# A change to a kernel

A Trainium2 kernel in raw Bass. Each change is traced through the code before it is run; then its result is given, and at the end why.

## The inputs

The reference program's inputs, by name, type and shape:

~~~text
L0_attn_x: float32 [16, 512, 128]
L0_attn_W_in: float32 [128, 512]
L0_attn_W_xp: float32 [256, 129]
L0_attn_W_B: float32 [64, 256]
L0_attn_W_C: float32 [64, 256]
L0_attn_W_out: float32 [256, 128]
L0_attn_D: float32 [256]
L0_attn_A_log: float32 []
L0_ffn_Wg: float32 [8, 128]
L0_ffn_ln_scale: float32 [8, 128]
L0_ffn_ln_bias: float32 [8, 128]
L0_ffn_W1: float32 [8, 128, 32]
L0_ffn_b1: float32 [8, 32]
L0_ffn_W2: float32 [8, 32, 128]
L0_ffn_b2: float32 [8, 128]
L1_attn_Wq: float32 [1024, 128]
L1_attn_Wk: float32 [1024, 128]
L1_attn_Wv: float32 [128, 128]
L1_attn_Wdl: float32 [192, 128]
L1_attn_Wdt: float32 [16, 128]
L1_attn_Wout: float32 [128, 128]
L1_attn_A_log: float32 [16]
L1_attn_dt_bias: float32 [16]
L1_attn_Lp: float32 [16, 12]
L1_attn_ln_g: float32 [128]
L1_attn_ln_b: float32 [128]
L1_ffn_wf: float32 [128, 128]
L1_ffn_uf: float32 [128, 128]
L1_ffn_bf: float32 [128]
L1_ffn_wi: float32 [128, 128]
L1_ffn_ui: float32 [128, 128]
L1_ffn_bi: float32 [128]
L1_ffn_wc: float32 [128, 128]
L1_ffn_uc: float32 [128, 128]
L1_ffn_bc: float32 [128]
L1_ffn_wo: float32 [128, 128]
L1_ffn_uo: float32 [128, 128]
L1_ffn_bo: float32 [128]
L1_ffn_in_c: float32 [128]
~~~

## The kernel

This version passes the check below. Parts that the changes do not touch are left out, as marked.

~~~python
import numpy as np
B, T, D = 16, 512, 128
TILES = T // 128
INNER, STATE = 256, 64
E, HID = 8, 32
H, HS, HD = 16, 64, 8
LEVELS = 10
CHUNK = 32
NODES = 32
EPS = 1e-5
BIG = 1e30
def _weight_columns():
# ... lines 13 to 31 left out
def build(nc, x, weights, consts, out):
# ... lines 33 to 39 left out
    with ExitStack() as ctx:
        def sb(name, cols, dt=fp32, rows=128):
            return ctx.enter_context(nc.sbuf_tensor(name, [rows, cols], dt))
# ... lines 43 to 49 left out
        def w(name, a=0, b=None, rows=128):
            at, width = wat[name]
            t = W if at < kept else gx
            at -= 0 if at < kept else kept
            return t[0:rows, at + a:at + (width if b is None else b)]
        def k(name, a=0, b=None, rows=128):
            at, width = cat[name]
            return K[0:rows, at + a:at + (width if b is None else b)]
# ... lines 58 to 66 left out
        expert_b = sb("expert_b", E * HID, bf16, 32)
# ... lines 68 to 71 left out
        mv0 = sb("mv0", TILES * 2)
        sm0 = sb("sm0", 8 * TILES)
# ... lines 74 to 76 left out
        xhT = sb("xhT", T)
        sp0 = sb("sp0", T)
        decay0 = sb("decay0", T)
# ... lines 80 to 87 left out
        mask_b = sb("mask_b", T, bf16, 32)
        oh_b = sb("oh_b", T, bf16, 32)
# ... lines 90 to 96 stand in the diff
        vdw = sb("vdw", TILES * VDW)
        lam = sb("lam", TILES * 160)
        dts = sb("dts", 10 * 64)
        cgC = sb("cgC", T, fp32, 16)
        cgt = sb("cgt", 64)
# ... lines 102 to 106 left out
        pair = sb("pair", TILES * 512)
        nodesT = sb("nodesT", TILES * 512)
        self_lam = sb("self_lam", TILES * 512)
        vp = sb("vp", 2048)
        nodes = vp
        vbd = sb("vbd", TILES * 512)
# ... lines 113 to 119 stand in the diff
        c2 = sb("c2", T)
        hx_dram = nc.dram_tensor("hx_scratch", (B, 128, T), fp32, kind="Internal").ap()
        res_dram = nc.dram_tensor("res_scratch", (B, 128, T), fp32, kind="Internal").ap()
        res = sb("res", T)
        WQ, WK = w("Wq"), w("Wk")
        P0 = [psum(f"p0_{n}") for n in range(3)]
        P1 = [psum(f"p1_{n}") for n in range(5)]
        names = """loaded folded setup_ps setup_ev setup_done
# ... lines 128 to 132 left out
            st1_ready mv1_ready ln1_ready r1_ready xn1_ready x1T_ps x1T_ready vdw_ps vdw_ready hx_stored
            lam_steps lam_ready dt_in dt_act dt_steps g_ready gT_ps cgC_ready cgT_ps cgt_ready cgc_ps
            lev_diff lev_neg e4_ready alpha_steps beta_ready vp_ready r_ps r_copied m_ps m_copied
# ... lines 136 to 142 stand in the diff
            return not (isinstance(i, int) and i == 0 and n == 0)
        def tile(t, n, width=128):
            return t[:, n * width:(n + 1) * width]
        def view(ap, spec, **sizes):
            return ap.rearrange(spec, **sizes)
        def spread(ap, shape):
            return ap.broadcast_to(shape)
# ... lines 150 to 159 left out
        def _(sp):
# ... lines 161 to 179 left out
            def stages(i, j):
                if j is not None:
                    load_x(j)
                if i is not None:
                    store_hx(i)
                    store_res(i)
            def after():
# ... lines 187 to 204 left out
        def _(pe):
            def before():
# ... lines 207 to 228 left out
                for g in range(4):
                    for n, (lhs, rhs) in enumerate(((WQ, WK), (WK, WQ))):
                        bank = (P1[3], P1[4])[n] if g % 2 == 0 else (P0[2], P0[1])[n]
# ... lines 232 to 240 left out
            def turn_x(j):
# ... lines 242 to 247 left out
                if later(j):
                    pe.wait_ge(R["g1_ready"], j)
# ... lines 250 to 253 left out
            def logits(j):
                if later(j):
                    pe.wait_ge(R["x1_ready"], j)
                pe.wait_ge(R["xnT_ready"], j + 1)
                pe.matmul(P0[2][0:32, :], w("WgT"), xnT[:, :], start=True, stop=True).then_inc(R["logit_ps"], 1)
                pe.matmul(P0[0][:, :], Mdelta[:, :], xnT[:, :], start=True, stop=True).then_inc(R["delta_ps"], 1)
# ... lines 260 to 282 stand in the diff
                    pe.wait_ge(R[name], j + 1)
                for n in range(TILES):
                    o, t = tile(P0[2], n), slice(128 * n, 128 * n + 128)
                    pe.matmul(o, y[:, t], w("Wout0", 0, D), start=True, stop=False)
                    pe.matmul(o, y[:, 128 * n + T:128 * n + T + 128], w("Wout0", D), start=False, stop=False)
                    pe.matmul(o, gelu[:, t], w("W2", 0, D), start=False, stop=False)
# ... lines 289 to 315 stand in the diff
                pe.wait_ge(R["gx_copied"], 16 * i + 13)
                pe.wait_ge(R["g_ready"], i + 1)
# ... lines 318 to 321 left out
            def sums_to_tokens(i):
                pe.wait_ge(R["loaded"], 48)
# ... lines 324 to 334 left out
            def left_halves(i):
                pe.wait_ge(R["vp_ready"], i + 1)
                for n in range(TILES):
# ... lines 338 to 341 left out
                    bank = P1[(3 + n) % 5]
# ... lines 343 to 347 left out
                    pe.matmul(bank[:, 0:cols], tile(xn1, n), vp[:, at:at + cols], start=True, stop=True)\
                        .then_inc(R["r_ps"], 1)
            def node_matrices(i):
                pe.wait_ge(R["r_copied"], 4 * i + 4)
                pe.wait_ge(R["lev_diff"], i + 1)
                for g in range(4):
                    bank = P1[(2 + g) % 5]
                    for a in range(4):
                        h = 4 * g + a
                        mm = pe.matmul(bank[:, 120 * a:120 * a + 120], tile(GT, h),
                                       view(rs[:, 0:1920], "p (n c) -> p n c", c=128)[:, :, HD * h:HD * h + HD],
                                       start=True, stop=True)
# ... lines 360 to 366 stand in the diff
                for c in range(4):
                    mm = pe.matmul(P1[1][32 * c:32 * c + 32, :], x1T[:, 128 * n + 32 * c:128 * n + 32 * c + 32],
                                   view(gx[:, :], "p (h t) -> p h t", h=H)[:, :, 128 * n + 32 * c:128 * n + 32 * c + 32],
# ... lines 370 to 375 stand in the diff
                    pe.wait_ge(R["dlam_ready"], 4 * i + n)
                pe.matmul(P1[2][:, :], k("left"), tile(nodesT, n, 512), start=True, stop=False)
# ... lines 378 to 384 stand in the diff
                for c in range(2):
                    pe.matmul(bank[64 * c:64 * c + 64, 0:128], x1T[:, 128 * n + 64 * c:128 * n + 64 * c + 64],
                              node(4 * n + c), start=True, stop=True)
                full = [4 * n + 2] + [[], [3], [7], [11, 7]][n]
                for a, m in enumerate(full):
# ... lines 390 to 397 stand in the diff
                    at = 512 * n + 128 * g
# ... lines 399 to 405 stand in the diff
                    mm = pe.matmul(P1[4][32 * c:32 * c + 32, 0:128], k("sum_heads"),
# ... lines 407 to 458 stand in the diff
                for n in range(TILES):
                    mm = pe.matmul(tile(P1[0], n), tile(c2, n), w("uo"), start=True, stop=True)
                mm.then_inc(R["cp_ps"], 1)
            schedule(pe, stages, before, after)
        @block.scalar
        def _(act):
            def logs():
                act.preload_act_table_set("natural_log_exp_and_others")
            def gelus():
                act.preload_act_table_set("gelu_and_others")
            def before():
# ... lines 470 to 478 left out
                act.activation(Mdelta[:, :], P1[1][:, 0:128], ACT.Copy).then_inc(R["setup_ev"], 1)
                act.wait_ge(R["setup_ps"], 4)
                act.activation(MB[:, :], P1[2][:, 0:256], ACT.Copy).then_inc(R["setup_ev"], 1)
                act.activation(MC[:, :], P1[2][:, 256:512], ACT.Copy).then_inc(R["setup_ev"], 1)
                act.mul(w("uo"), w("uo"), 0.5).then_inc(R["setup_ev"], 1)
                for g in range(4):
                    for n, dst in enumerate((G, GT)):
                        bank = (P1[3], P1[4])[n] if g % 2 == 0 else (P0[2], P0[1])[n]
                        act.wait_ge(R["setup_ps"], 5 + 2 * g + n)
                        act.activation(tile(dst, g, 512), bank[:, :], ACT.Copy, scale=HS ** -0.5)\
                            .then_inc(R["setup_ev"], 1)
                act.wait_ge(R["setup_ev"], 14)
# ... lines 491 to 502 stand in the diff
                if later(j):
                    act.wait_ge(R["z1_ps"], j)
                act.wait_ge(R["xnT_ps"], j + 1)
                act.activation(xnT[:, :], P0[0][:, :], ACT.Copy).then_inc(R["xnT_ready"], 1)
                if later(j):
                    act.wait_ge(R["u1_ps"], j)
                act.wait_ge(R["xhT_ps"], j + 1)
                act.activation(xhT[:, :], P0[1][:, :], ACT.Copy).then_inc(R["xhT_ready"], 1)
            def delta(j):
# ... lines 512 to 521 left out
            def xi_copy(j):
                if later(j):
                    act.wait_ge(R["yd1_ready"], j)
                for q, bank in ((0, 1), (1, 2)):
                    act.wait_ge(R[f"xi{q}_ps"], j + 1)
                    act.activation(tile(xi, q, T), P0[bank][:, :], ACT.Copy).then_inc(R[f"xi{q}_ready"], 1)
            def gates0(j):
                for q, bank in ((0, 1), (1, 2)):
                    if later(j):
                        act.wait_ge(R[f"y{q}_ready"], j)
                    act.wait_ge(R[f"z{q}_ps"], j + 1)
                    act.activation(tile(th, q, T), P0[bank][:, :], ACT.Tanh, scale=0.5).then_inc(R[f"th{q}_ready"], 1)
                if later(j):
                    act.wait_ge(R["out0_ps"], j)
                for q in range(2):
# ... lines 537 to 551 stand in the diff
                if later(i):
                    act.wait_ge(R["vbd_ready"], 4 * i)
                if later(i):
                    act.wait_ge(R["vp_ready"], i)
                if later(i):
# ... lines 557 to 563 stand in the diff
                        if later(i):
                            act.wait_ge(R["s_ps"], 4 * i)
                    act.wait_ge(R["gx_ps"], 16 * i + h + 1)
                    act.activation(tile(gx, h, T), P1[h % 5][:, :], ACT.Copy).then_inc(R["gx_copied"], 1)
            def gate_logs(i):
                act.wait_ge(R["dt_in"], i + 1)
                act.activation(dts[:, 64:128], dts[:, 0:64], ACT.Abs).then_inc(R["dt_act"], 1)
                act.wait_ge(R["dt_act"], 3 * i + 1)
                act.activation(dts[:, 128:192], dts[:, 64:128], ACT.Exp, scale=-1.0).then_inc(R["dt_act"], 1)
                act.wait_ge(R["dt_act"], 3 * i + 2)
                act.activation(dts[:, 192:256], dts[:, 128:192], ACT.Ln, bias=1.0).then_inc(R["dt_act"], 1)
            def lam_logs(i):
# ... lines 576 to 589 left out
            def level_decay(i):
                act.wait_ge(R["lev_neg"], i + 1)
                act.activation(e4[:, :], lev[:, :], ACT.Exp).then_inc(R["e4_ready"], 1)
            def pair_decay(i):
                act.wait_ge(R["diff_min"], i + 1)
                act.activation(pair[:, :], pair[:, :], ACT.Exp).then_inc(R["decay_ready"], 1)
            def left_halves(i):
                if later(i):
                    act.wait_ge(R["m_ps"], 4 * i)
                for n in range(TILES):
                    cols = 384 if n == 3 else 512
                    act.wait_ge(R["r_ps"], 4 * i + n + 1)
                    act.activation(rs[:, 512 * n:512 * n + cols], P1[(3 + n) % 5][:, 0:cols], ACT.Copy)\
                        .then_inc(R["r_copied"], 1)
            def node_matrices(i):
                if later(i):
                    act.wait_ge(R["lev_ps"], 4 * i)
                for g in range(4):
                    act.wait_ge(R["m_ps"], 4 * i + g + 1)
                    src = view(P1[(2 + g) % 5][:, 0:480], "p (a n e) -> p a n e", a=4, e=HD)
                    dst = view(ms[:, 0:1920], "p (n g a e) -> p g a n e", g=4, a=4, e=HD)[:, g]
                    for a in range(4):
                        cp = act.activation(dst[:, a], src[:, a], ACT.Copy)
                    cp.then_inc(R["m_copied"], 1)
            def project_out(i):
                act.wait_ge(R["ytT_ps"], i + 1)
                act.activation(ytT[:, :], P1[1][:, :], ACT.Copy).then_inc(R["ytT_ready"], 1)
            def recurrence(i):
# ... lines 618 to 659 stand in the diff
            def before():
                dve.wait_ge(R["loaded"], 48)
# ... lines 662 to 686 left out
                step(dve.tensor_scalar(w("gates_c"), w("gates_c"), 0.5, None, ALU.mult))
                step(dve.tensor_scalar(w("gate_b", 0, 2), w("gate_b", 0, 2), 0.5, None, ALU.mult))
# ... lines 689 to 693 left out
            def stats(src, st, mv, st_ready, mv_ready, i):
                for n in range(TILES):
                    last = dve.bn_stats(st[:, 6 * n:6 * n + 6], tile(src, n))
                last.then_inc(R[st_ready], 1)
                dve.wait_ge(R["loaded"], 48)
                dve.wait_ge(R[st_ready], i + 1)
                for n in range(TILES):
                    last = dve.bn_aggr(mv[:, 2 * n:2 * n + 2], st[:, 6 * n:6 * n + 6])
                last.then_inc(R[mv_ready], 1)
            def normalise(dst, src, mv, r):
                for n in range(TILES):
                    last = dve.tensor_scalar(tile(dst, n), tile(src, n), mv[:, 2 * n:2 * n + 1], r[:, n:n + 1],
                                             ALU.subtract, ALU.mult)
                return last
            def norm0(j):
# ... lines 709 to 753 left out
            def delta(j):
                dve.wait_ge(R["sp0_steps"], 3 * j + 3)
                if later(j):
                    dve.wait_ge(R["h1_ready"], j)
                dve.scalar_tensor_tensor(decay0[:, :], P0[0][:, :], 0.0, sp0[:, :], ALU.max, ALU.add)\
                    .then_inc(R["delta_ready"], 1)
# ... lines 760 to 781 left out
            def gates0(j):
# ... lines 783 to 791 left out
            def sum0(j):
                dve.wait_ge(R["out0_ps"], j + 1)
                if later(j):
                    dve.wait_ge(R["res_init"], j)
                dve.tensor_tensor(x1[:, :], P0[2][:, :], xin[:, :], ALU.add).then_inc(R["x1_ready"], 1)
            def norm1(i):
                dve.wait_ge(R["x1_ready"], i + 1)
# ... lines 799 to 806 stand in the diff
                c = lambda n: dts[:, 64 * n:64 * n + 64]
                heads = lambda ap: view(ap, "p (k h) -> p k h", k=TILES)
                dve.wait_ge(R["vdw_ready"], 4 * i + 4)
                dve.tensor_tensor(heads(c(0)), view(vdw[:, :], "p (k c) -> p k c", k=TILES)[:, :, 288:304],
                                  spread(w("dtb").unsqueeze(1), [128, TILES, H]), ALU.add).then_inc(R["dt_in"], 1)
                dve.wait_ge(R["dt_act"], 3 * i + 2)
                dve.tensor_scalar(c(4), c(2), 1.0, 1.0, ALU.add, ALU.subtract).then_inc(R["dt_steps"], 1)
                dve.wait_ge(R["dt_act"], 3 * i + 3)
                dve.wait_ge(R["dt_steps"], 6 * i + 1)
                dve.scalar_tensor_tensor(c(5), c(4), 0.0, c(4), ALU.is_equal, ALU.add).then_inc(R["dt_steps"], 1)
# ... lines 817 to 833 left out
            def node_rows(i):
# ... lines 835 to 849 left out
                if later(i):
                    dve.wait_ge(R["c_ready"], i)
                dve.transpose(nodesT[:, :], nodes[:, :]).then_inc(R["nodesT_ready"], 1)
            def sums(i):
                dve.wait_ge(R["gT_ps"], i + 1)
                dve.tensor_tensor_scan(cgC[:, :], ones[:, :], P1[1][0:16, :], 0.0, ALU.mult, ALU.add)\
                    .then_inc(R["cgC_ready"], 1)
                dve.wait_ge(R["cgT_ps"], i + 1)
# ... lines 858 to 868 stand in the diff
                dve.tensor_tensor(view(lev[:, 0:128], "p (a m) -> p a m", a=2), view(P[:, 64:192], "p (a m) -> p a m", a=2),
                                  spread(cgt[:, :].unsqueeze(1), [128, 2, 64]), ALU.subtract)
# ... lines 871 to 873 left out
                dve.tensor_tensor(view(lev[:, 192:256], "p (a h) -> p a h", a=TILES),
                                  spread(P[:, 224:240].unsqueeze(1), [128, TILES, H]),
                                  view(cgt[:, :], "p (a h) -> p a h", a=TILES), ALU.subtract).then_inc(R["lev_diff"], 1)
# ... lines 877 to 888 left out
                e = view(e4[:, :], "p (l k h) -> p k l h", l=4, k=TILES)
                if later(i):
# ... lines 891 to 900 stand in the diff
                dve.tensor_tensor(tile(pair, n, 512), tile(pair, n, 512), P1[2][:, :], ALU.mult)\
                    .then_inc(R["dlam_ready"], 1)
                dve.wait_ge(R["s_ps"], 4 * i + n + 1)
                dve.wait_ge(R["dlam_ready"], 4 * i + n + 1)
                dve.tensor_tensor(tile(pair, n, 512), tile(pair, n, 512), P1[1][:, :], ALU.mult)\
                    .then_inc(R["w_ready"], 1)
            def level_sum(i, n):
                dve.wait_ge(R["lev_ps"], 4 * i + n + 1)
# ... lines 909 to 920 left out
            def own_heads(i, n):
                dve.wait_ge(R["y1_ps"], 4 * i + n + 1)
                if later(i, n // 2):
                    dve.wait_ge(R["y2_ps"], 4 * i + n - 1)
                dve.tensor_tensor(view(tile(ym, n % 2, 512), "p (m a e) -> p m a e", m=16, a=4),
                                  view(P1[3][:, :], "p (m a e) -> p m a e", m=16, a=4),
                                  spread(k("own_head").unsqueeze(1).unsqueeze(3), [128, 16, 4, HD]), ALU.mult)\
                    .then_inc(R["ym_ready"], 1)
            def tile_sum(i, n):
                dve.wait_ge(R["y2_ps"], 4 * i + n + 1)
                dve.wait_ge(R["levsum_ready"], 4 * i + n + 1)
                if n == 0:
                    if later(i):
                        dve.wait_ge(R["ytT_ps"], i)
                dve.tensor_tensor(tile(yt, n), lvs[:, :], P1[4][:, 0:128], ALU.add).then_inc(R["yt_ready"], 1)
            def norm2(i):
# ... lines 937 to 947 stand in the diff
                    dve.wait_ge(R["c_ready"], i)
                dve.scalar_tensor_tensor(tf[:, :], tf[:, :], 1.0, c2[:, :], ALU.add, ALU.mult).then_inc(R["fa_ready"], 1)
                dve.wait_ge(R["tg_ready"], i + 1)
                dve.wait_ge(R["ti_ready"], i + 1)
                dve.scalar_tensor_tensor(ti[:, :], ti[:, :], 1.0, tg[:, :], ALU.add, ALU.mult).then_inc(R["ib_ready"], 1)
                dve.wait_ge(R["fa_ready"], i + 1)
                dve.wait_ge(R["ib_ready"], i + 1)
                dve.wait_ge(R["g_ps"], i + 1)
# ... lines 956 to 986 stand in the diff
                                  spread(w("bo").unsqueeze(1), [128, TILES, D]), ALU.add).then_inc(R["cp_ready"], 1)
                dve.wait_ge(R["cp_ready"], 1)
                def add_tanh(b):
                    dve.wait_ge(R["fin_tanh"], b + 1)
                    t = tile(y, b % 2, T)
                    dve.tensor_tensor(t, t, tile(gelu, b % 2, T), ALU.add).then_inc(R["fin_add"], 1)
                for b in range(B):
                    dve.wait_ge(R[f"fin_loaded{b % 2}"], 32 * (b // 2 + 1))
                    t = tile(gelu, b % 2, T)
                    dve.tensor_tensor(t, t, xi[:, 0:T], ALU.add).then_inc(R["fin_sum"], 1)
                    if b >= 1:
                        add_tanh(b - 1)
                add_tanh(B - 1)
# ... lines 1000 to 1026 stand in the diff
                    bt = view(beta[:, 80 * n:80 * n + 80], "p (s h) -> p s h", h=H)
                    for slot, count in runs:
                        last = pool.tensor_tensor(view(vp[:, at:at + 128 * count], "p (s h e) -> p s h e", s=count, e=HD),
                                                  spread(v.unsqueeze(1), [128, count, H, HD]),
                                                  spread(bt[:, slot:slot + count].unsqueeze(3), [128, count, H, HD]),
# ... lines 1032 to 1050 stand in the diff
    return a.reshape(n, rows, -1).transpose(1, 0, 2).reshape(rows, -1)
def _pack(columns, parts):
# ... lines 1053 to 1141 left out
~~~

## The check

Each version is built for the chip and then run in the instruction-level simulator with its race detector on. The run must end, and the outputs must be finite and agree with the reference within bounds. A version can fail by a data race, a semaphore race, a deadlock, NaN or inf, wrong values, a read of memory that it has not written, or a refusal by the build. The simulator fills memory that was never written with NaN and refuses most reads of bytes that still belong to an earlier tile. The race detector takes semaphore waits and drains, with what follows from them, as order. Queue order serves between TensorE's matmuls and transposes, except in the row-tile case below; on another engine it does not order a compute instruction's write after an earlier compute instruction's read, whatever the distance. It also counts as data races, when nothing orders them, two engines on one PSUM bank and 32-partition quadrant, reads included; two matmuls from different row tiles of one tiling mode into one bank and quadrant; and two Pool instructions in which different Q7 cores both read or both write the same 16 partitions, the cores being counted from each operand's start partition. A wait on an engine's compute instruction covers its earlier compute instructions. Most reads of SBUF or PSUM bytes last written under another tensor's name are refused, padding included.

## Change 1, to the kernel above

~~~diff
--- before.py
+++ after.py
@@ -90,7 +90,11 @@
         x1 = sb("x1", T)
         st1 = sb("st1", TILES * 6)
         mv1 = sb("mv1", TILES * 2)
-        sm1 = sb("sm1", 4 * TILES)
+        sm1 = sb("sm1", 2 * TILES)
+        st2 = sb("st2", TILES * 6)
+        mv2 = sb("mv2", TILES * 2)
+        sm2 = sb("sm2", 2 * TILES)
+        skip = sb("skip", T)
         xn1 = sb("xn1", T)
         x1T = sb("x1T", T)
         VDW = 432
@@ -113,7 +117,7 @@
         rs = sb("rs", 2048)
         ms = sb("ms", 2048)
         yt, ytT, ob = rs[:, 0:T], rs[:, T:2 * T], rs[:, 2 * T:3 * T]
-        tf, ti, tg = nodesT[:, 0:T], nodesT[:, T:2 * T], nodesT[:, 2 * T:3 * T]
+        tf, ti, tg = sp0, decay0, rs[:, 3 * T:4 * T]
         ym = sb("ym", 2 * 512)
         lv = sb("lv", 512)
         lvs = sb("lvs", 128)
@@ -136,7 +140,7 @@
             gx_ps gx_copied cgrow_ready diff_ready diff_min decay_ready nodes_ready nodesT_ready self_ready
             s_ps lam_ps dlam_ready w_ready vbd_ready y1_ps ym_ready y2_ps lev_ps lev_ready levsum_ready
             yt_ready ytT_ps ytT_ready wo_ps ob_ready st2_ready mv2_ready ln2_ready r2_ready n_ready
-            res_init ng_ready res_ready res_stored f_ps i_ps g_ps tf_ready ti_ready tg_ready fa_ready ib_ready c_ready
+            res_init skip_ready ng_ready res_ready res_stored f_ps i_ps g_ps tf_ready ti_ready tg_ready fa_ready ib_ready c_ready
             cp_ps cp_ready fin_loaded0 fin_loaded1 fin_sum fin_tanh fin_add fin_stored""".split()
         R = {n: sem(n) for n in names}
         def later(i, n=0):
@@ -260,23 +264,34 @@
             def project(j, bank, free, value, lhs, done):
                 pe.wait_ge(R[free], value)
                 pe.matmul(P0[bank][:, :], lhs, xnT[:, :], start=True, stop=True).then_inc(R[done], 1)
-            def scan_in(j):
+            def scan_xb(j):
                 project(j, 1, "xhT_ready", j + 1, w("Win", 0, 128), "xi0_ps")
                 project(j, 2, "top1_steps", 7 * j + 1, w("Win", 128, 256), "xi1_ps")
                 project(j, 0, "delta_ready", j + 1, MB[:, 0:128], "b0_ps")
                 project(j, 1, "xi0_ready", j + 1, MB[:, 128:256], "b1_ps")
+            def scan_c(j):
                 project(j, 2, "xi1_ready", j + 1, MC[:, 0:128], "c0_ps")
                 project(j, 0, "bx0_ready", j + 1, MC[:, 128:256], "c1_ps")
-            def gate_in(j):
-                project(j, 1, "bx1_ready", j + 1, w("Win", 256, 384), "z0_ps")
-                project(j, 2, "ch0_ready", j + 1, w("Win", 384, 512), "z1_ps")
+            def gate_z(j):
+                if later(j):
+                    project(j, 1, "tf_ready", j, w("Win", 256, 384), "z0_ps")
+                    project(j, 2, "ti_ready", j, w("Win", 384, 512), "z1_ps")
+                else:
+                    project(j, 1, "bx1_ready", 1, w("Win", 256, 384), "z0_ps")
+                    project(j, 2, "ch0_ready", 1, w("Win", 384, 512), "z1_ps")
+            def gate_u(j):
                 pe.wait_ge(R["top1_steps"], 7 * j + 7)
-                for q, bank, free, done in ((0, 0, "ch1_ready", "u0_ps"), (1, 1, "sz0_ready", "u1_ps")):
-                    pe.wait_ge(R[free], j + 1)
-                    pe.matmul(P0[bank][:, :], expert_b[0:8, 128 * q:128 * q + 128], mask_b[0:8, :],
+                for q in range(2):
+                    if q == 1:
+                        pe.wait_ge(R["sz0_ready"], j + 1)
+                    elif later(j):
+                        pe.wait_ge(R["tg_ready"], j)
+                    else:
+                        pe.wait_ge(R["ch1_ready"], 1)
+                    pe.matmul(P0[q][:, :], expert_b[0:8, 128 * q:128 * q + 128], mask_b[0:8, :],
                               start=True, stop=False)
-                    pe.matmul(P0[bank][:, :], w("W1", 128 * q, 128 * q + 128), xhT[:, :],
-                              start=False, stop=True).then_inc(R[done], 1)
+                    pe.matmul(P0[q][:, :], w("W1", 128 * q, 128 * q + 128), xhT[:, :],
+                              start=False, stop=True).then_inc(R[f"u{q}_ps"], 1)
             def out0(j):
                 pe.wait_ge(R["sz1_ready"], j + 1)
                 for name in ("y0_ready", "y1_ready", "g0_ready", "g1_ready"):
@@ -289,27 +304,28 @@
                     pe.matmul(o, gelu[:, 128 * n + T:128 * n + T + 128], w("W2", D), start=False, stop=False)
                     mm = pe.matmul(o, oh_b[0:24, t], b2_b[0:24, :], start=False, stop=True)
                 mm.then_inc(R["out0_ps"], 1)
-            def turn_x1(i):
-                if later(i):
-                    pe.wait_ge(R["lev_ready"], 4 * i)
-                pe.wait_ge(R["xn1_ready"], i + 1)
+            def turn_x1(j):
+                if later(j):
+                    pe.wait_ge(R["lev_ready"], 4 * j)
+                pe.wait_ge(R["xn1_ready"], j + 1)
                 for n in range(TILES):
                     mm = pe.transpose(tile(P1[0], n), tile(xn1, n), ident)
                 mm.then_inc(R["x1T_ps"], 1)
-            def values(i):
-                pe.wait_ge(R["x1T_ready"], i + 1)
-                for n, free in enumerate(("ob_ready", "tf_ready", "ti_ready", "tg_ready")):
-                    if later(i):
-                        pe.wait_ge(R[free], i)
-                    pe.matmul(P1[1 + n][:, 0:VDW], tile(x1T, n), w("Wvdw"), start=True, stop=True)\
+            def values(j):
+                pe.wait_ge(R["x1T_ready"], j + 1)
+                for n, free in enumerate(("dlam_ready", "ym_ready", "yt_ready", "x1T_ready")):
+                    if n < 3 and later(j):
+                        pe.wait_ge(R[free], 4 * j)
+                    pe.matmul(P1[(2 + n) % 5][:, 0:VDW], tile(x1T, n), w("Wvdw"), start=True, stop=True)\
                         .then_inc(R["vdw_ps"], 1)
             def heads(i, a, b):
                 for h in range(a, b):
                     if h == 0:
-                        pe.wait_ge(R["x1T_ready"], i + 1)
-                    elif h < 5:
-                        pe.wait_ge(R["vdw_ready"], 4 * i + h)
-                    else:
+                        pe.wait_ge(R["vdw_ready"], 4 * i + 4)
+                    elif h == 1:
+                        if later(i):
+                            pe.wait_ge(R["ob_ready"], i)
+                    elif h >= 5:
                         pe.wait_ge(R["gx_copied"], 16 * i + h - 4)
                     pe.matmul(P1[h % 5][:, :], tile(G, h), x1T[:, :], start=True, stop=True).then_inc(R["gx_ps"], 1)
             def gates_to_rows(i):
@@ -360,7 +376,7 @@
                     mm.then_inc(R["m_ps"], 1)
             def pairs(i, n):
                 if n == 0:
-                    pe.wait_ge(R["m_copied"], 4 * i + 4)
+                    pe.wait_ge(R["r_copied"], 4 * i + 4)
                     pe.wait_ge(R["gx_copied"], 16 * i + 16)
                 else:
                     pe.wait_ge(R["w_ready"], 4 * i + n)
@@ -370,6 +386,7 @@
                                    start=True, stop=True)
                 mm.then_inc(R["s_ps"], 1)
                 if n == 0:
+                    pe.wait_ge(R["m_copied"], 4 * i + 1)
                     pe.wait_ge(R["nodesT_ready"], i + 1)
                     pe.wait_ge(R["self_ready"], i + 1)
                 else:
@@ -378,7 +395,7 @@
                 pe.matmul(P1[2][:, :], ident, tile(self_lam, n, 512), start=False, stop=True).then_inc(R["lam_ps"], 1)
             def levels(i, n):
                 pe.wait_ge(R["m_copied"], 4 * i + 4)
-                if later(i, n):
+                if n > 0:
                     pe.wait_ge(R["lev_ready"], 4 * i + n)
                 node = lambda a: tile(ms, a)
                 bank = P1[0]
@@ -390,8 +407,9 @@
                     mm = pe.matmul(bank[:, 128 * (a + 1):128 * (a + 2)], tile(x1T, n), node(m), start=True, stop=True)
                 mm.then_inc(R["lev_ps"], 1)
             def chunk_values(i, n):
-                if later(i, n):
+                if n > 0:
                     pe.wait_ge(R["ym_ready"], 4 * i + n)
+                pe.wait_ge(R["m_copied"], 4 * i + 4)
                 pe.wait_ge(R["w_ready"], 4 * i + n + 1)
                 pe.wait_ge(R["vbd_ready"], 4 * i + n + 1)
                 for g in range(4):
@@ -399,7 +417,7 @@
                     mm = pe.matmul(tile(P1[3], g), pair[:, at:at + 128], vbd[:, at:at + 128], start=True, stop=True)
                 mm.then_inc(R["y1_ps"], 1)
             def chunk_sums(i, n):
-                if later(i, n):
+                if n > 0:
                     pe.wait_ge(R["yt_ready"], 4 * i + n)
                 pe.wait_ge(R["ym_ready"], 4 * i + n + 1)
                 for c in range(4):
@@ -407,52 +425,82 @@
                                    view(tile(ym, n % 2, 512), "p (g c v) -> p g c v", g=4, c=4)[:, :, c, :],
                                    start=True, stop=True)
                 mm.then_inc(R["y2_ps"], 1)
-            def project_out(i):
+            def turn_out(i):
                 pe.wait_ge(R["w_ready"], 4 * i + 4)
                 pe.wait_ge(R["yt_ready"], 4 * i + 4)
                 for n in range(TILES):
                     mm = pe.transpose(tile(P1[1], n), tile(yt, n), ident)
                 mm.then_inc(R["ytT_ps"], 1)
+            def project_out(i):
                 pe.wait_ge(R["ytT_ready"], i + 1)
                 for n in range(TILES):
                     mm = pe.matmul(tile(P1[1], n), tile(ytT, n), w("WoutT"), start=True, stop=True)
                 mm.then_inc(R["wo_ps"], 1)
-            def recurrence(i):
+            def recurrence(i, j):
                 if later(i):
                     pe.wait_ge(R["c_ready"], i)
-                for n, (free, value, done) in enumerate((("dlam_ready", 4 * i + 4, "f_ps"), ("ym_ready", 4 * i + 4, "i_ps"),
-                                                         ("yt_ready", 4 * i + 4, "g_ps"))):
-                    pe.wait_ge(R[free], value)
-                    pe.matmul(P1[2 + n][:, :], w("gates_x", 128 * n, 128 * n + 128), x1T[:, :], start=True, stop=False)
-                    pe.matmul(P1[2 + n][:, :], w("gates_c", 128 * n, 128 * n + 128), c2[:, :],
+                for n, (bank, free, done) in enumerate(((1, "bx1_ready", "f_ps"), (2, "ch0_ready", "i_ps"),
+                                                        (0, "ch1_ready", "g_ps"))):
+                    if j is not None:
+                        pe.wait_ge(R[free], j + 1)
+                    else:
+                        pe.wait_ge(R[("g1_ready", "x1_ready", "g0_ready")[n]], B)
+                    pe.matmul(P0[bank][:, :], w("gates_x", 128 * n, 128 * n + 128), x1T[:, :], start=True, stop=False)
+                    pe.matmul(P0[bank][:, :], w("gates_c", 128 * n, 128 * n + 128), c2[:, :],
                               start=False, stop=True).then_inc(R[done], 1)
             def stages(i, j):
                 if i is not None:
-                    turn_x1(i)
-                    values(i)
                     heads(i, 0, 8)
                 if j is not None:
                     turn_x(j)
+                if i is not None:
+                    heads(i, 8, H)
+                if j is not None:
                     logits(j)
                 if i is not None:
-                    heads(i, 8, H)
                     gates_to_rows(i)
+                if j is not None:
+                    scan_xb(j)
+                if i is not None:
                     sums_to_tokens(i)
                 if j is not None:
-                    scan_in(j)
+                    scan_c(j)
                 if i is not None:
                     left_halves(i)
                     node_matrices(i)
-                    for n in range(TILES):
-                        pairs(i, n)
-                        levels(i, n)
-                        chunk_values(i, n)
-                        chunk_sums(i, n)
+                    pairs(i, 0)
+                    levels(i, 0)
+                    recurrence(i, j)
+                    chunk_values(i, 0)
+                    pairs(i, 1)
+                    chunk_sums(i, 0)
+                    levels(i, 1)
+                if j is not None:
+                    gate_z(j)
+                if i is not None:
+                    chunk_values(i, 1)
+                    pairs(i, 2)
+                    chunk_sums(i, 1)
+                    levels(i, 2)
+                if j is not None:
+                    gate_u(j)
+                if i is not None:
+                    chunk_values(i, 2)
+                    pairs(i, 3)
+                    chunk_sums(i, 2)
+                    levels(i, 3)
+                if j is not None:
+                    out0(j)
+                if i is not None:
+                    chunk_values(i, 3)
+                    chunk_sums(i, 3)
+                    turn_out(i)
+                if j is not None:
+                    turn_x1(j)
+                if i is not None:
                     project_out(i)
-                    recurrence(i)
-                if j is not None:
-                    gate_in(j)
-                    out0(j)
+                if j is not None:
+                    values(j)
             def after():
                 pe.wait_ge(R["c_ready"], B)
                 pe.wait_ge(R["lev_ready"], 4 * B)
@@ -491,12 +539,12 @@
                 act.mul(neg_a0[:, :], neg_a0[:, :], -1.0).then_inc(R["setup_done"], 1)
             def rstd0(j):
                 act.wait_ge(R["mv0_ready"], j + 1)
-                act.activation(sm0[:, 0:4], view(mv0[:, :], "p (k s) -> p k s", s=2)[:, :, 1], ACT.Ln, bias=EPS_COL)\
+                act.activation(sm0[:, 0:4], view(mv0[:, :], "p (k s) -> p k s", s=2)[:, :, 1], ACT.Ln, bias=EPS)\
                     .then_inc(R["ln0_steps"], 1)
                 act.wait_ge(R["ln0_steps"], 2 * j + 1)
                 act.activation(sm0[:, 4:8], sm0[:, 0:4], ACT.Exp, scale=-0.5).then_inc(R["r0_ready"], 1)
                 act.wait_ge(R["vr_steps"], 2 * j + 2)
-                act.activation(sm0[:, 16:20], sm0[:, 12:16], ACT.Ln, bias=EPS_COL).then_inc(R["ln0_steps"], 1)
+                act.activation(sm0[:, 16:20], sm0[:, 12:16], ACT.Ln, bias=EPS).then_inc(R["ln0_steps"], 1)
                 act.wait_ge(R["ln0_steps"], 2 * j + 2)
                 act.activation(sm0[:, 20:24], sm0[:, 16:20], ACT.Exp, scale=-0.5).then_inc(R["q0_ready"], 1)
             def turned(j):
@@ -537,15 +585,16 @@
                     act.wait_ge(R[f"u{q}_ps"], j + 1)
                     act.activation(tile(gelu, q, T), P0[q][:, :], ACT.Gelu, bias=bias_u[:, q:q + 1])\
                         .then_inc(R[f"g{q}_ready"], 1)
-            def rstd(i, mv, ready, ln, done):
+            def rstd(i, mv, sm, ready, ln, done):
                 act.wait_ge(R[ready], i + 1)
-                act.activation(sm1[:, 0:4], view(mv, "p (k s) -> p k s", s=2)[:, :, 1], ACT.Ln, bias=EPS_COL)\
+                act.activation(sm[:, 0:4], view(mv, "p (k s) -> p k s", s=2)[:, :, 1], ACT.Ln, bias=EPS)\
                     .then_inc(R[ln], 1)
                 act.wait_ge(R[ln], i + 1)
-                act.activation(sm1[:, 4:8], sm1[:, 0:4], ACT.Exp, scale=-0.5).then_inc(R[done], 1)
+                act.activation(sm[:, 4:8], sm[:, 0:4], ACT.Exp, scale=-0.5).then_inc(R[done], 1)
             def turned1(i):
                 if later(i):
                     act.wait_ge(R["g_ps"], i)
+                    act.wait_ge(R["lev_ps"], 4 * i)
                 act.wait_ge(R["x1T_ps"], i + 1)
                 act.activation(x1T[:, :], P1[0][:, :], ACT.Copy).then_inc(R["x1T_ready"], 1)
             def values(i):
@@ -557,7 +606,8 @@
                     act.wait_ge(R["hx_stored"], 16 * i)
                 for n in range(TILES):
                     act.wait_ge(R["vdw_ps"], 4 * i + n + 1)
-                    act.activation(tile(vdw, n, VDW), P1[1 + n][:, 0:VDW], ACT.Copy).then_inc(R["vdw_ready"], 1)
+                    act.activation(tile(vdw, n, VDW), P1[(2 + n) % 5][:, 0:VDW], ACT.Copy)\
+                        .then_inc(R["vdw_ready"], 1)
             def heads(i, a, b):
                 for h in range(a, b):
                     if h == 0:
@@ -618,42 +668,50 @@
                 for n, (ps, dst, done, scale) in enumerate((("f_ps", tf, "tf_ready", 0.5), ("i_ps", ti, "ti_ready", 0.5),
                                                             ("g_ps", tg, "tg_ready", 1.0))):
                     act.wait_ge(R[ps], i + 1)
-                    act.activation(dst[:, :], P1[2 + n][:, :], ACT.Tanh, bias=w("gate_b", n, n + 1), scale=scale)\
+                    act.activation(dst[:, :], P0[(1 + n) % 3][:, :], ACT.Tanh, bias=w("gate_b", n, n + 1), scale=scale)\
                         .then_inc(R[done], 1)
             def stages(i, j):
+                if i is not None:
+                    gate_logs(i)
+                    heads(i, 0, 4)
+                    lam_logs(i)
+                    heads(i, 4, 8)
+                if j is not None:
+                    rstd0(j)
+                if i is not None:
+                    heads(i, 8, 12)
+                if j is not None:
+                    turned(j)
+                if i is not None:
+                    heads(i, 12, H)
+                if j is not None:
+                    delta(j)
+                    xi_copy(j)
+                if i is not None:
+                    level_decay(i)
+                    left_halves(i)
+                    pair_decay(i)
+                    node_matrices(i)
+                gelus()
+                if i is not None:
+                    recurrence(i)
+                if j is not None:
+                    gates0(j)
                 logs()
-                if i is not None:
-                    rstd(i, mv1[:, :], "mv1_ready", "ln1_ready", "r1_ready")
-                    turned1(i)
-                    values(i)
-                    gate_logs(i)
-                    lam_logs(i)
-                    heads(i, 0, 8)
-                if j is not None:
-                    rstd0(j)
-                    turned(j)
-                    delta(j)
-                if i is not None:
-                    heads(i, 8, H)
-                if j is not None:
-                    xi_copy(j)
-                if i is not None:
-                    level_decay(i)
-                    pair_decay(i)
-                    left_halves(i)
-                    node_matrices(i)
+                if j is not None:
+                    rstd(j, mv1[:, :], sm1, "mv1_ready", "ln1_ready", "r1_ready")
+                if i is not None:
                     project_out(i)
-                    rstd(i, mv1[:, :], "mv2_ready", "ln2_ready", "r2_ready")
+                if j is not None:
+                    turned1(j)
+                    values(j)
+                if i is not None:
+                    rstd(i, mv2[:, :], sm2, "mv2_ready", "ln2_ready", "r2_ready")
+            def after():
                 gelus()
-                if i is not None:
-                    recurrence(i)
-                if j is not None:
-                    gates0(j)
-            def after():
                 for b in range(B):
                     act.wait_ge(R["fin_sum"], b + 1)
                     act.activation(tile(gelu, b % 2, T), tile(gelu, b % 2, T), ACT.Tanh).then_inc(R["fin_tanh"], 1)
-            EPS_COL = EPS
             schedule(act, stages, before, after)
         @block.vector
         def _(dve):
@@ -799,8 +857,7 @@
                 stats(x1, st1, mv1, "st1_ready", "mv1_ready", i)
                 dve.wait_ge(R["r1_ready"], i + 1)
                 if later(i):
-                    dve.wait_ge(R["ob_ready"], i)
-                if later(i):
+                    dve.wait_ge(R["skip_ready"], i)
                     dve.wait_ge(R["r_ps"], 4 * i)
                 normalise(xn1, x1, mv1, sm1[:, 4:8]).then_inc(R["xn1_ready"], 1)
             def gates1(i):
@@ -858,11 +915,6 @@
                 if later(i):
                     dve.wait_ge(R["diff_ready"], i)
                 dve.tensor_copy(cgt[:, :], P1[2][:, 0:64]).then_inc(R["cgt_ready"], 1)
-                dve.wait_ge(R["cgt_ready"], i + 1)
-                if later(i):
-                    dve.wait_ge(R["y1_ps"], 4 * i)
-                dve.transpose(view(pair[:, :], "p (m t) -> p m t", t=CHUNK), spread(cgt[:, :].unsqueeze(2), [128, 64, CHUNK]))\
-                    .then_inc(R["cgrow_ready"], 1)
             def level_factors(i):
                 dve.wait_ge(R["cgc_ps"], i + 1)
                 P = P1[2]
@@ -891,10 +943,19 @@
                     dve.wait_ge(R["vp_ready"], i)
                 dve.tensor_tensor(bt[:, :, 0:2], spread(e[:, :, 0:1], [128, TILES, 2, H]), bm[:, :, 0:2], ALU.mult)
                 dve.tensor_tensor(bt[:, :, 2:5], e[:, :, 1:4], bm[:, :, 2:5], ALU.mult).then_inc(R["beta_ready"], 1)
-            def pair_min(i):
+            def pair_exponents(i):
+                dve.wait_ge(R["cgt_ready"], i + 1)
+                if later(i):
+                    dve.wait_ge(R["y1_ps"], 4 * i)
+                dve.transpose(view(pair[:, :], "p (m t) -> p m t", t=CHUNK), spread(cgt[:, :].unsqueeze(2), [128, 64, CHUNK]))\
+                    .then_inc(R["cgrow_ready"], 1)
+                pw = view(pair[:, :], "p (m t) -> p m t", t=CHUNK)
+                dve.wait_ge(R["cgrow_ready"], i + 1)
+                dve.tensor_tensor(pw, pw, spread(cgt[:, :].unsqueeze(2), [128, 64, CHUNK]), ALU.subtract)\
+                    .then_inc(R["diff_ready"], 1)
                 dve.wait_ge(R["diff_ready"], i + 1)
                 dve.tensor_scalar(pair[:, :], pair[:, :], 0.0, None, ALU.min).then_inc(R["diff_min"], 1)
-            def decay_lam(i, n):
+            def pair_weights(i, n):
                 if n == 0:
                     dve.wait_ge(R["decay_ready"], i + 1)
                 dve.wait_ge(R["lam_ps"], 4 * i + n + 1)
@@ -937,11 +998,11 @@
                 dve.wait_ge(R["wo_ps"], i + 1)
                 if later(i):
                     dve.wait_ge(R["ng_ready"], i)
-                dve.tensor_tensor(ob[:, :], P1[1][:, :], xn1[:, :], ALU.add).then_inc(R["ob_ready"], 1)
+                dve.tensor_tensor(ob[:, :], P1[1][:, :], skip[:, :], ALU.add).then_inc(R["ob_ready"], 1)
                 dve.wait_ge(R["ob_ready"], i + 1)
-                stats(ob, st1, mv1, "st2_ready", "mv2_ready", i)
+                stats(ob, st2, mv2, "st2_ready", "mv2_ready", i)
                 dve.wait_ge(R["r2_ready"], i + 1)
-                normalise(ob, ob, mv1, sm1[:, 4:8]).then_inc(R["n_ready"], 1)
+                normalise(ob, ob, mv2, sm2[:, 4:8]).then_inc(R["n_ready"], 1)
             def recurrence(i):
                 dve.wait_ge(R["tf_ready"], i + 1)
                 if later(i):
@@ -956,31 +1017,49 @@
                 dve.scalar_tensor_tensor(c2[:, :], tf[:, :], 0.5, ti[:, :], ALU.mult, ALU.add).then_inc(R["c_ready"], 1)
             def stages(i, j):
                 if i is not None:
-                    norm1(i)
                     gates1(i)
+                if j is not None:
+                    norm0(j)
+                if i is not None:
                     lam_sum(i)
                     node_rows(i)
                 if j is not None:
-                    norm0(j)
                     top1(j)
                     delta(j)
                 if i is not None:
                     sums(i)
                     level_factors(i)
-                    pair_min(i)
+                    pair_exponents(i)
                 if j is not None:
                     scans(j)
                 if i is not None:
-                    for n in range(TILES):
-                        decay_lam(i, n)
-                        level_sum(i, n)
-                        own_heads(i, n)
-                        tile_sum(i, n)
+                    pair_weights(i, 0)
+                    level_sum(i, 0)
+                    own_heads(i, 0)
+                    pair_weights(i, 1)
+                    tile_sum(i, 0)
+                    recurrence(i)
+                    level_sum(i, 1)
+                    own_heads(i, 1)
+                    pair_weights(i, 2)
+                    tile_sum(i, 1)
+                if j is not None:
+                    gates0(j)
+                if i is not None:
+                    level_sum(i, 2)
+                    own_heads(i, 2)
+                    pair_weights(i, 3)
+                    tile_sum(i, 2)
+                    level_sum(i, 3)
+                if j is not None:
+                    sum0(j)
+                if i is not None:
+                    own_heads(i, 3)
+                    tile_sum(i, 3)
+                if j is not None:
+                    norm1(j)
+                if i is not None:
                     norm2(i)
-                    recurrence(i)
-                if j is not None:
-                    gates0(j)
-                    sum0(j)
             def after():
                 dve.wait_ge(R["cp_ps"], 1)
                 dve.tensor_tensor(view(xi[:, 0:T], "p (k d) -> p k d", d=D), view(P1[0][:, :], "p (k d) -> p k d", d=D),
@@ -1000,27 +1079,32 @@
             schedule(dve, stages, before, after)
         @block.gpsimd
         def _(pool):
-            def stages(i, j):
-                if i is None:
-                    return
-                pool.wait_ge(R["x1_ready"], i + 1)
-                if later(i):
-                    pool.wait_ge(R["res_stored"], 16 * i)
+            def residual(j):
+                pool.wait_ge(R["x1_ready"], j + 1)
+                if later(j):
+                    pool.wait_ge(R["res_stored"], 16 * j)
                 pool.tensor_tensor(view(res[:, :], "p (k d) -> p k d", d=D), view(x1[:, :], "p (k d) -> p k d", d=D),
                                    spread(w("lnbias").unsqueeze(1), [128, TILES, D]), ALU.add).then_inc(R["res_init"], 1)
+            def own_values(i):
+                pool.wait_ge(R["vdw_ready"], 4 * i + 4)
+                if later(i):
+                    pool.wait_ge(R["y1_ps"], 4 * i)
+                for n in range(TILES):
+                    v = view(vdw[:, VDW * n:VDW * n + 128], "p (g v) -> p g v", g=4)
+                    pool.tensor_tensor(view(tile(vbd, n, 512), "p (g c v) -> p g c v", g=4, c=4),
+                                       spread(v.unsqueeze(2), [128, 4, 4, 32]),
+                                       spread(k("own_chunk").unsqueeze(1).unsqueeze(3), [128, 4, 4, 32]), ALU.mult)\
+                        .then_inc(R["vbd_ready"], 1)
+            def own_level(i):
                 pool.wait_ge(R["lam_ready"], i + 1)
                 if later(i):
                     pool.wait_ge(R["lam_ps"], 4 * i)
                 pool.tensor_tensor(view(self_lam[:, :], "p (m t) -> p m t", t=CHUNK),
                                    spread(view(lam[:, :], "p (m l) -> p m l", l=LEVELS)[:, :, 0:1], [128, 64, CHUNK]),
                                    spread(k("diag").unsqueeze(1), [128, 64, CHUNK]), ALU.mult).then_inc(R["self_ready"], 1)
-                pool.wait_ge(R["cgrow_ready"], i + 1)
-                pw = view(pair[:, :], "p (m t) -> p m t", t=CHUNK)
-                pool.tensor_tensor(pw, pw, spread(cgt[:, :].unsqueeze(2), [128, 64, CHUNK]), ALU.subtract)\
-                    .then_inc(R["diff_ready"], 1)
+            def level_values(i):
+                pool.wait_ge(R["nodesT_ready"], i + 1)
                 pool.wait_ge(R["beta_ready"], i + 1)
-                if later(i):
-                    pool.wait_ge(R["r_ps"], 4 * i)
                 at = 0
                 for n, runs in enumerate((((0, 5),), ((0, 3), (4, 1)), ((0, 4),), ((0, 3),))):
                     v = view(vdw[:, VDW * n:VDW * n + 128], "p (h e) -> p h e", e=HD)
@@ -1032,19 +1116,28 @@
                                                   ALU.mult)
                         at += 128 * count
                 last.then_inc(R["vp_ready"], 1)
-                if later(i):
-                    pool.wait_ge(R["y1_ps"], 4 * i)
-                for n in range(TILES):
-                    v = view(vdw[:, VDW * n:VDW * n + 128], "p (g v) -> p g v", g=4)
-                    pool.tensor_tensor(view(tile(vbd, n, 512), "p (g c v) -> p g c v", g=4, c=4),
-                                       spread(v.unsqueeze(2), [128, 4, 4, 32]),
-                                       spread(k("own_chunk").unsqueeze(1).unsqueeze(3), [128, 4, 4, 32]), ALU.mult)\
-                        .then_inc(R["vbd_ready"], 1)
+            def keep_skip(i):
+                pool.wait_ge(R["loaded"], 48)
+                if later(i):
+                    pool.wait_ge(R["ob_ready"], i)
+                pool.tensor_copy(skip[:, :], xn1[:, :]).then_inc(R["skip_ready"], 1)
+            def finish(i):
                 pool.wait_ge(R["n_ready"], i + 1)
                 pool.tensor_tensor(view(ob[:, :], "p (k d) -> p k d", d=D), view(ob[:, :], "p (k d) -> p k d", d=D),
                                    spread(w("lng").unsqueeze(1), [128, TILES, D]), ALU.mult).then_inc(R["ng_ready"], 1)
                 pool.wait_ge(R["ng_ready"], i + 1)
                 pool.tensor_tensor(res[:, :], res[:, :], ob[:, :], ALU.add).then_inc(R["res_ready"], 1)
+            def stages(i, j):
+                if i is None:
+                    residual(j)
+                    return
+                own_values(i)
+                own_level(i)
+                keep_skip(i)
+                level_values(i)
+                finish(i)
+                if j is not None:
+                    residual(j)
             schedule(pool, stages, lambda: None, lambda: None)
 def _columns_of(a, rows=128):
     n = a.shape[0] // rows
~~~

### Trace

1. Hunks in order.
 - `sm1` shrinks to 8 columns; `st2`, `mv2`, `sm2`, `skip` are new.
 - `tf, ti, tg` move from `nodesT` to `sp0`, `decay0`, `rs[:, 1536:2048]`.
 - Semaphore `skip_ready` is new.
 - PE: `scan_in` and `gate_in` are split. `values` uses banks P1[2,3,4,0]; `heads`, `pairs`, `levels`, `chunk_*` change their waits. Gate recurrence moves to P0[1,2,0], and `stages` is reordered.
 - ACT: EPS is used directly, `rstd` gets an `sm` argument, `turned1` gains `lev_ps`, and `stages` is reordered.
 - DVE: the `cgt_ready` wait leaves `sums`; `pair_exponents` takes over Pool's subtract; `norm2` uses `skip`, `st2`, `mv2`, `sm2`; `stages` is reordered.
 - Pool: split into functions, with `keep_skip` added.

2. Space and shapes. Growth is 24+8+8-8+512 = 544 columns, or 2176 bytes. The total cannot be formed from the printed lines. `sm1[:, 4:8]` is the last printed use and fits 8 columns.

3. P1 banks at the turn of batches. `turn_x1(j)` writes P1[0] after `lev_ready` 4j. `values(j)` writes banks 2, 3, 4 after `dlam_ready`, `ym_ready`, `yt_ready` 4j, and bank 0 after `x1T_ready` j+1. ACT reads `P1[(2 + n) % 5]`, the same banks. `heads(i)` h=0 waits `vdw_ready` 4i+4, which frees 2, 3, 4, 0. h=1 waits `ob_ready` i for bank 1. h=5 waits 16i+1 copies, h=15 waits 16i+11. These agree.

4. P1 banks inside a batch. r uses 3,4,0,1 and m uses 2,3,4,0. `pairs(i,0)` writes bank 1 after `r_copied` 4i+4 and bank 2 after `m_copied` 4i+1, which is g=0 in bank 2. `levels(i,0)` and `chunk_values(i,0)` wait `m_copied` 4i+4, covering 0, 3 and 4. Dropping the batch-crossing waits at n=0 loses nothing, because those banks were handed through `values` and `heads`.

5. P0 banks. f takes bank 1 after `bx1_ready`, i takes bank 2 after `ch0_ready`, g takes bank 0 after `ch1_ready`, all j+1. ACT reads `P0[(1 + n) % 3]`: 1, 2, 0. Then z0, z1, u0 wait `tf_ready`, `ti_ready`, `tg_ready` j, the counts for batch i=j-1. At j=0 the old waits with value 1 remain. With j None the waits are `g1_ready`, `x1_ready`, `g0_ready` at 16, the last readers of banks 1, 2, 0. Closed.

6. Is `sp0` free when tf lands? DVE `delta(j)` reads it before the scans, and `f_ps` follows `bx1_ready`, so yes. The next softplus write follows `xnT_ps`, which needs DVE `norm0(j+1)`, issued after `recurrence(i)`. DVE's own next `decay0` write waits `sp0_steps` and inherits that order.

7. Is `decay0` free when ti lands? ACT waits `i_ps`, which needs `ch0_ready` j+1. The scans at 760-781 are left out; a second scan after `ch0` would expose `decay0`. The printed lines do not establish that order.

8. `tg` in `rs[1536:2048]` overlaps r columns 1536-1919. `node_matrices` reads them on PE before `g_ps`, and the Trainium skill says matmuls complete in program order. The next r copy waits `r_ps`, behind Pool's `vp_ready`, behind DVE `nodesT_ready`, after the `ib` read. That chain also covers Pool's `ob` read in `finish(i)`.

9. In the printed lines `nodesT` waits only `c_ready` i, now raised after tile 0. Could PE still read tiles 1-3? DVE already waited `lam_ps` 4(i-1)+4 in `pair_weights(i-1,3)`. Closed.

10. `sums` lost the wait on `cgt_ready`, yet `level_factors` reads `cgt` on DVE. The Trainium skill says DVE's automatic DRAIN does not make a same-engine read-after-write safe. The wait left is `cgc_ps`. The cgc values lie in P1[2], the bank DVE reads to write `cgt`, so in a race-free kernel PE must hold that matmul behind `cgt_ready`. The body at 324-334 is left out, but PE code there is untouched. `pair_exponents` has its own `cgt_ready` wait.

11. `lvs`: the old `decay_lam(n+1)` followed `tile_sum(n)` and its self-wait covered the read. Now `level_sum(i,3)` directly follows `tile_sum(i,2)`. Inside `level_sum`, `lvs` can be formed only from `lv`, after a wait for the instruction that made `lv`; that instruction follows `tile_sum`. Its lines are left out, yet DVE's read of what DVE itself wrote needs such a wait or an explicit drain, and either covers `tile_sum`. `tile_sum` waits `levsum_ready`, covering the earlier `lv` read.

12. `skip`: Pool reads `xn1` after `vdw_ready` 4i+4, which follows `x1T_ready` and `xn1_ready`. `norm1(j)` overwrites `xn1` after `skip_ready` j and `r_ps` 4j. `norm2(i)` reads `skip` after `wo_ps`, behind `vp_ready`, which Pool raises after `keep_skip`; this holds also at i=15 with no `norm1`. The copy for i waits `ob_ready` i, so the prior read is over.

13. Pool `res`: `finish` waits `ng_ready`, later than `res_init` on Pool, so the add sees the initial value. `residual(j)` waits `res_stored` 16j. `level_values` dropped `r_ps`; `nodesT_ready` on DVE follows `norm1`'s `r_ps` 4i wait and the transpose's read of `nodes`.

14. `x1T`: `turned1(j)` follows `x1T_ps`, which is behind every PE read for i. `vdw` overwrites follow `x1T_ps` too, hence DVE's reads in `gates1(i)`. The store wait `hx_stored` 16j is met by `store_hx(i)` in the same stage.

15. Deadlock walk, middle stage. ACT copies heads 0-7, then `rstd0(j)`; PE turns x after head 7 and needs 12 copies by head 15, which ACT gives before heads 12-15. `scan_c` needs `bx0_ready`; DVE gets there after `level_factors`, needing `e4_ready`, which ACT raises after `xi_copy`. PE recurrence needs `ch1_ready` before chunk 0, and DVE scans before `pair_weights(0)`. `gate_u` needs `sz0_ready`; DVE reaches `gates0` after `tile_sum(1)`, whose `y2_ps` PE already gave. `out0` comes after `levels(3)`, and DVE waits it after `level_sum(3)`. At the end PE runs `turn_out`, `turn_x1(j)`, `project_out`, `values(j)`, ACT runs `rstd(j)`, `project_out`, `turned1`, `values`, and DVE `norm1(j)` then `norm2(i)`: no cycle.

16. Tables: `gelus()` precedes Tanh and Gelu, `logs()` precedes Ln, and the level and pair Exp run before `gelus()`. The table at the very first stage rests on left-out `before` lines.

17. No printed line gives a fault. The riskiest new access is ACT's tanh write into `decay0`, guarded by `i_ps` behind `ch0_ready`; closure depends on both scans preceding `ch0`. The `cgt` read is closed by `cgc_ps` on the shared bank. The forecast is a pass, with a data race as the main alternative.

Verdict before the run: it passes the check (chance of passing: 77 in 100).

### Result

The version passed the check.

## Why change 1 passed

A near version failed with a data race:

~~~text
RaceCondition: Single-core race (core 0)
READ(nodesT) without proper synchronization with prior op WRITE(nodesT) which is Activation instruction #98, but this READ is only synchronized with Activation instructions through #96.
Prior Instruction I-1339 : ACT Activation wait:S[i_ps]>=1 out=[dt.float32@nodesT_set+512:[[2048, 128], [1, 512]]] in=[dt.float32@p0_2_set:[[512, 128], [1, 512]], dt.float32@W_set+3080:[[3339, 128], [1, 1]], 0.5, 0] func=ActivationFunctionType.Tanh  update:S[ti_ready]++1
[cut]
~~~

From that version to this one:

~~~diff
--- before.py
+++ after.py
@@ -118,5 +118,5 @@
         ms = sb("ms", 2048)
         yt, ytT, ob = rs[:, 0:T], rs[:, T:2 * T], rs[:, 2 * T:3 * T]
-        tf, ti, tg = nodesT[:, 0:T], nodesT[:, T:2 * T], nodesT[:, 2 * T:3 * T]
+        tf, ti, tg = sp0, decay0, rs[:, 3 * T:4 * T]
         ym = sb("ym", 2 * 512)
         lv = sb("lv", 512)
~~~

The easiest place to break was the storage for the gate tanh results. The PE now issues `recurrence(i, j)` after `pairs(i, 0)` but before `pairs(i, 1)`, `pairs(i, 2)` and `pairs(i, 3)`, each of which reads `tile(nodesT, n, 512)`. ACT may therefore write `tf, ti, tg` while three of the four tiles are still to be read.

The near version kept `ti` in `nodesT[:, T:2 * T]`. Its message names ACT's write of `nodesT_set+512`, 512 columns wide, waiting on `i_ps`: exactly tile 1. The READ is not named; it is likely the matmul of `k("left")` with `tile(nodesT, 1, 512)` in `pairs(0, 1)`. It was synchronized with ACT only through #96, while the write is #98. In the old order `recurrence` followed all four tiles.

The line `tf, ti, tg = sp0, decay0, rs[:, 3 * T:4 * T]` removes the overlap. The `tg` columns are disjoint from `yt`, `ytT` and `ob`. `node_matrices` reads `rs` up to column 1919, but the PE issues it before the gate matmul that raises `g_ps`. The scan lines that use `decay0` are left out; the pass shows their order suffices for the detector. The deciding rule, that nothing may leave such a read and write unordered, comes from the check and the message.

On a chip. No chip run of this version is shown, and a pass in the simulator leaves that open.

The trace in hindsight. Steps 6 to 8 decided it by testing the new homes of `tf`, `ti` and `tg`, though no step said that tiles 1 to 3 of `nodesT` are still to be read when the tanh results land. Step 15 is false in "needs 12 copies by head 15": the wait is `16 * i + h - 4`, so 11 copies of the batch; ACT's 12 still suffice. Step 7 left the `decay0` order open, and steps 10 and 11 inferred unseen waits for `cgt` and `lvs`; the pass settles all three for the simulator. Steps 6 and 16 also leaned on left-out lines.

To carry over. When a stage is moved ahead of loop trips that it used to follow, list every buffer it writes, aliases included, and check each against the reads of the trips that now come later.
